# A change to a kernel

A Trainium2 kernel in raw Bass. Each change is traced through the code before it is run; then its result is given, and at the end why.

## The inputs

From the reference program:

~~~python
kernel_name = 'mk_prb_d4_jaxref_r8_629be7'
~~~

The reference program's inputs, by name, type and shape:

~~~text
L0_attn_x: float32 [4, 256, 512]
L0_attn_wq: float32 [512, 512]
L0_attn_wk: float32 [512, 512]
L0_attn_wv: float32 [512, 512]
L0_attn_wo: float32 [512, 512]
L0_ffn_gate_qweight: int32 [64, 1376]
L0_ffn_gate_scales: float32 [4, 1376]
L0_ffn_gate_qzeros: int32 [4, 172]
L0_ffn_gate_g_idx: int32 [512]
L0_ffn_up_qweight: int32 [64, 1376]
L0_ffn_up_scales: float32 [4, 1376]
L0_ffn_up_qzeros: int32 [4, 172]
L0_ffn_up_g_idx: int32 [512]
L0_ffn_down_qweight: int32 [172, 512]
L0_ffn_down_scales: float32 [10, 512]
L0_ffn_down_qzeros: int32 [10, 64]
L0_ffn_down_g_idx: int32 [1376]
L1_attn_w_qkv: float32 [768, 512]
L1_attn_b_qkv: float32 [768]
L1_attn_w_o: float32 [512, 512]
L1_attn_b_o: float32 [512]
L1_ffn_W_gate: float32 [1376, 512]
L1_ffn_W_up: float32 [1376, 512]
L1_ffn_W_down: float32 [512, 1376]
L2_attn_Wq: float32 [512, 4096]
L2_attn_bq: float32 [4096]
L2_attn_Wk: float32 [512, 4096]
L2_attn_bk: float32 [4096]
L2_attn_Wv: float32 [512, 4096]
L2_attn_bv: float32 [4096]
L2_attn_Wo: float32 [4096, 512]
L2_attn_bo: float32 [512]
L2_attn_gq: float32 [4096]
L2_attn_gk: float32 [4096]
L2_ffn_w1: float32 [1376, 512]
L2_ffn_w3: float32 [1376, 512]
L2_ffn_w2: float32 [512, 1376]
L2_ffn_lora_A1: float32 [16, 512]
L2_ffn_lora_B1: float32 [1376, 16]
L2_ffn_lora_A3: float32 [16, 512]
L2_ffn_lora_B3: float32 [1376, 16]
L2_ffn_lora_A2: float32 [16, 1376]
L2_ffn_lora_B2: float32 [512, 16]
L3_attn_wq_w: float32 [512, 512]
L3_attn_wq_b: float32 [512]
L3_attn_wk_w: float32 [16, 512]
L3_attn_wk_b: float32 [16]
L3_attn_wv_w: float32 [16, 512]
L3_attn_wv_b: float32 [16]
L3_attn_wo_w: float32 [512, 512]
L3_attn_wo_b: float32 [512]
L3_ffn_w1: float32 [1792, 512]
L3_ffn_w1_scale: float32 [14, 4]
L3_ffn_w3: float32 [1792, 512]
L3_ffn_w3_scale: float32 [14, 4]
L3_ffn_w2: float32 [512, 1792]
L3_ffn_w2_scale: float32 [4, 14]
~~~

## The kernel

This version passes the check below. Parts that the changes do not touch are left out, as marked.

~~~python
from contextlib import ExitStack
import numpy as np
import concourse.bass as bass
from concourse import mybir
P = 128
BATCH, SEQ, D = 4, 256, 512
TOK = BATCH * SEQ
HALF = 512
NH = TOK // HALF
KT = D // P
SLOTS = 4
HEADS, HD = 32, 16
HPC = P // HD
QC = HEADS // HPC
# ... lines 15 to 17 left out
F0 = 1376
# ... lines 19 to 23 left out
LORA = 2.0
RANK = 16
# ... lines 26 to 33 left out
I32 = mybir.dt.int32
ALU = mybir.AluOpType
ACT = mybir.ActivationFunctionType
AX = mybir.AxisListType
C_ID, C_MEAN, C_MEAN2, C_ROT0, C_ROT1 = 0, 128, 256, 384, 512
C_MASK = 640
# ... lines 40 to 46 stand in the diff
    c[:, C_MEAN:C_MEAN + P] = 1.0 / D
    c[:, C_MEAN2:C_MEAN2 + P] = 1.0 / INNER2
    for p in range(P):
        h, d = p - p % HD, p % HD
        if d < HD // 2:
# ... lines 52 to 58 left out
    c[:, C_MASK:C_MASK + P] = np.where(np.arange(P)[:, None] >= np.arange(P)[None], 0.0, MASKED)
    c[np.arange(P), C_PAIR + np.arange(P) // HD % 2] = 1.0 / np.sqrt(np.float32(HD))
    freq = (1.0 / 10000.0 ** (np.arange(0, HD, 2, dtype=np.float32) / HD)).astype(np.float32)
    ang = np.outer(np.arange(SEQ, dtype=np.float32), freq).astype(np.float32)
    half = ang[:, np.arange(P) % (HD // 2)].T
    pair = ang[:, (np.arange(P) % HD) // 2].T
# ... lines 65 to 70 stand in the diff
class Signal:
    def __init__(self, sem):
        self.sem = sem
        self.count = 1
    def reserve(self, n):
        base = self.count
        self.count += n
        return base
class Stage:
    norm = None
    heads = None
def build(nc, t, out):
    ctx = ExitStack()
    with ctx:
        def sb(name, shape, dt=F32):
            return ctx.enter_context(nc.sbuf_tensor(name, shape, dt))
        signals = []
        def sig(name):
            signals.append(Signal(ctx.enter_context(nc.semaphore(name))))
            return signals[-1]
        cst = sb("cst", [P, C_WIDTH])
        shift = sb("shift", [P, 1], I32)
        ident = cst[:, C_ID:C_ID + P]
# ... lines 94 to 106 left out
        nat = sb("nat", [P, SLOTS, D])
        w_hi = sb("w_hi", [P, SLOTS, D], F32R)
        w_lo = sb("w_lo", [P, SLOTS, D], F32R)
        arena_at = nc.sbuf_base
        def arena(*tensors):
            with ExitStack() as own:
                made = [own.enter_context(nc.sbuf_tensor(n, s, *(dt or [F32]))) for n, s, *dt in tensors]
            assert nc.sbuf_base == arena_at
            return made
        F11, F14 = -(-F0 // P), F3 // P
        x_nat, = arena(("x_nat", [P, TOK // P, D]))
        cen, sq, inv = arena(("cen", [P, KT, TOK]), ("sq", [P, KT, TOK]), ("inv", [P, TOK]))
        ROWS_DOWN = slice(64, 64 + GROUPS_DOWN)
        h0_hi, h0_lo, sgf0, hot, hot_d, packed, zero, scale, deq, zero_d, scale_d = arena(
            ("h0_hi", [P, F11, TOK], F32R), ("h0_lo", [P, F11, TOK], F32R), ("sgf0", [P, 2, NH, HALF]),
            ("hot", [P, F0]), ("hot_d", [P, F0]), ("packed", [P, F0 // PACK], I32),
            ("zero", [P, F0]), ("scale", [P, F0]), ("deq", [P, 2, D]),
            ("zero_d", [P, D]), ("scale_d", [P, D]))
# ... lines 125 to 133 stand in the diff
        STACK = P // ST
        PAIRS = HPC // 2
        WIDE = 64
        def rows_width(n_v):
            return TOK // P * n_v * HPC * VW + WIDE - VW
        at_k, km0_hi, km0_lo, at_rows, at_p, at_pt, at_on, at_small, q0_hi, q0_lo, qs0, ks0, qs1, ks1 = arena(
# ... lines 140 to 144 left out
        _, _, km0, _, _, _, _, _, _, _, at_q, at_v = arena(
# ... lines 146 to 149 left out
        st_hi, st_q, st_qs, st_ks, st_rows, st_p, st_pt, st_on, st_small = arena(
# ... lines 151 to 153 left out
        _, st_lo, _, st_k, km_hi, km_lo, _, _, _, _, st_v = arena(
# ... lines 155 to 159 left out
        heads0, heads1 = Stage(), Stage()
# ... lines 161 to 169 left out
        rms, ssq, raw2, sq2, rms_rows = arena(
            ("rms", [P, 2, TOK]), ("ssq", [P, 2, TOK]), ("raw2", [P, SLOTS, TOK]), ("sq2", [P, SLOTS, TOK]),
            ("rms_rows", [P, 2, TOK // P]))
        (rms_, qk_raw, qk_hi, qk_lo, val2, p2, pt2, bv2, o2_hi, o2_lo, wo_nat, wo_hi, wo_lo, small2) = arena(
# ... lines 174 to 181 left out
        acc = [[bank[2], bank[3]], [bank[4], bank[5]]]
        qk_dram = nc.dram_tensor("qk_scratch", (H2, 2, P, TOK), F32).ap()
        phase = ctx.enter_context(nc.semaphore("phase"))
        begun = ctx.enter_context(nc.semaphore("begun"))
        x_in = sig("x_in")
# ... lines 187 to 194 stand in the diff
        turned = sig("turned")
        unpacked = sig("unpacked")
        centred = sig("centred")
        dequant = sig("dequant")
        hi = sig("hi")
# ... lines 200 to 228 left out
        stack_in = [[sig(f"stack{slot}_{pair}_in") for pair in range(HPC // 2)] for slot in range(2)]
# ... lines 230 to 256 left out
        STAGES = ["start", "up0", "down0", "in0", "prep0", "att0", "wo0",
                  "up1", "down1", "in1", "prep1", "att1", "wo1",
                  "up2", "down2", "qk2", "rms2", "att2",
# ... lines 260 to 265 left out
        def bcast(ap, n):
            return ap.unsqueeze(1).broadcast_to([ap.shape[0], n, ap.shape[1]])
        def tail_bcast(ap, n):
            return ap.unsqueeze(2).broadcast_to([ap.shape[0], ap.shape[1], n])
        def at(half):
            return slice(half * HALF, (half + 1) * HALF)
        def plan_chunks(n, mode, per_slot):
            s = Stage()
            s.n, s.mode = n, mode
            s.lo0, s.hi0, s.used0 = lo.reserve(n), hi.reserve(n), used.reserve(n)
            s.turned0 = turned.reserve(n if mode != "direct" else 0)
            s.scaled0 = scaled.reserve(n if mode == "scaled" else 0)
# ... lines 278 to 296 left out
        def pool_scale(pool, s, i, j, w, factors):
            pool.wait_ge(loaded[j].sem, loaded_count(s, i, j))
            v = nat[:, j, 0:w].rearrange("p (k c) -> p k c", c=P)
            nc.gpsimd.tensor_tensor(v, v, tail_bcast(factors, P), ALU.mult).then_inc(scaled.sem, 1)
        def pe_turn(pe, s, i, j, views, adapter=None):
            if s.mode == "scaled":
                pe.wait_ge(scaled.sem, s.scaled0 + i + 1)
            else:
                pe.wait_ge(loaded[j].sem, loaded_count(s, i, j))
            pe.wait_ge(lo.sem, s.lo0 + before(i, 2))
            for k, v in enumerate(views):
                rows, width = v.shape[0], v.free_size()
                to = turn_bank[j % 2][0:width, k * P:k * P + rows]
# ... lines 310 to 322 left out
        def dve_dequant(dve, s, i, j, parts):
            dve.wait_ge(loaded[j].sem, loaded_count(s, i, j))
# ... lines 325 to 346 left out
        def act_hi(act, s, i, j, parts):
            if s.mode == "direct":
                act.wait_ge(loaded[j].sem, loaded_count(s, i, j))
# ... lines 350 to 354 left out
            src = chunk_source(s, j)
# ... lines 356 to 358 left out
        def dve_lo(dve, s, i, j, parts):
            dve.wait_ge(hi.sem, s.hi0 + i + 1)
            src = chunk_source(s, j)
# ... lines 362 to 364 left out
        def pe_chunk(pe, s, i, j, rows, rhs, to, first=True, last=True, norm=None):
# ... lines 366 to 388 left out
        def sp_start(sp):
            def get(into, dst, src):
                sp.dma_start(dst, src, allow_slow_non_contiguous=True).then_inc(into.sem, 16)
# ... lines 392 to 395 left out
            sp.wait_ge(cleared.sem, 2)
# ... lines 397 to 402 left out
        def sp_columns(sp):
            def get(dst, src):
                sp.dma_start(dst, src, allow_slow_non_contiguous=True).then_inc(cols_in.sem, 16)
# ... lines 406 to 427 left out
        def pe_start(pe, s):
            pe.wait_ge(cst_in.sem, cst_in.count)
            pe.wait_ge(x_in.sem, x_in.count)
# ... lines 431 to 439 left out
        def dve_start(dve):
# ... lines 441 to 444 left out
            ins.then_inc(cleared.sem, 1)
            dve.wait_ge(cst_in.sem, cst_in.count)
            dve.wait_ge(tables_in.sem, tables_in.count)
            dve_tables(dve, tables_gate)
        def act_start(act, s):
            act.wait_ge(cst_in.sem, cst_in.count)
# ... lines 451 to 473 left out
        def sp_end(sp, s):
# ... lines 475 to 477 left out
            sp.wait_ge(io.sem, io.count + 16 * (TOK // P))
# ... lines 479 to 500 left out
        def dve_norm(dve, s, before=None, opening=None):
            for half, k in TILES:
                dve.wait_ge(step_a.sem, s.a0 + half + 1)
                nc.vector.tensor_tensor(cen[:, k, at(half)], xT[:, k, at(half)], acc[0][half][:, :], ALU.subtract)\
                  .then_inc(step_b.sem, 1)
            if before:
                before()
            for half in range(NH):
                dve.wait_ge(step_c.sem, s.c0 + NH * KT + half + 1)
                nc.vector.reciprocal(inv[:, at(half)], inv[:, at(half)]).then_inc(step_d.sem, 1)
                dve.wait_ge(step_d.sem, s.d0 + (KT + 1) * half + 1)
                for k in range(KT):
                    nc.vector.tensor_tensor(cen[:, k, at(half)], cen[:, k, at(half)], inv[:, at(half)], ALU.mult)\
                      .then_inc(step_d.sem, 1)
                if half == 0:
                    if opening:
                        opening()
                    low_norm(dve, s, half)
# ... lines 519 to 524 left out
        def act_norm(act, s, opening=None):
            for n, (half, k) in enumerate(TILES):
# ... lines 527 to 539 left out
        def plan_up(width, mode, dmas, gate, up, h, sgf, spread=None, adapters=False, scales=None):
            nf = -(-width // P)
            s = plan_chunks(2 * nf, mode, dmas)
            s.nf, s.width, s.gate, s.up, s.h, s.sg, s.hf = nf, width, gate, up, h, sgf[:, 0], sgf[:, 1]
            s.spread, s.adapters, s.scales = spread, adapters, scales
            s.half00 = half0.reserve(2 * nf)
            s.gate0, s.up0 = gate_read.reserve(2 * nf), up_read.reserve(2 * nf)
            s.hhi0, s.hlo0 = h_hi_done.reserve(2 * nf), h_lo_done.reserve(2 * nf)
# ... lines 548 to 565 left out
        def up_cols(s, ft):
            if isinstance(ft, int):
                return slice(ft * P, min((ft + 1) * P, s.width))
            return bass.ds(ft * P, P)
        def sp_up(sp, s, opening=False):
            def load(i, j, ft):
                sp_slot(sp, s, i)
                w = (s.gate, s.up)[j % 2]
                if s.mode == "dequant":
                    cols = up_cols(s, ft)
# ... lines 576 to 578 left out
                    for x in range(PACK):
                        sp.dma_start(v[x:P:PACK, :, 0:n], w.rearrange("(k r) c -> r k c", r=words)[:, :, cols])\
                          .then_inc(loaded[j].sem, 16)
                else:
                    rows = up_cols(s, ft)
                    n = rows.stop - rows.start if isinstance(rows, slice) else P
                    sp.dma_start(nat[0:n, j, :], w[rows, :]).then_inc(loaded[j].sem, 16)
            up_rounds(sp, s, load, lambda i, j, ft: None, opening, LEAD_LOAD)
        def pe_up(pe, s, opening=False):
            def ahead(i, j, ft):
                if s.mode == "dequant":
                    pe_spread(pe, s, i, j, slice(0, P), hot, (zero, scale), D * (j % 2), [(k, P) for k in range(KT)],
                              up_cols(s, ft))
# ... lines 592 to 599 stand in the diff
                pe_chunk(pe, s, i, j, [P] * KT, xn, acc[j % 2], norm=s.norm if j == 0 else None)
            up_rounds(pe, s, ahead, work, opening)
        def act_up(act, s, opening=False):
            def work(i, j, ft):
                for half in range(NH):
                    if j % 2 == 0:
                        if half == 0:
                            act.wait_ge(half0.sem, s.half00 + i + 1)
                            act.wait_ge(up_read.sem, s.up0 + 2 * ft)
# ... lines 609 to 611 left out
                    else:
                        act.wait_ge(up_read.sem, s.up0 + 2 * ft + half + 1)
                        nc.scalar.activation(s.h[0][:, bass.ds(ft, 1), at(half)].rearrange("p o c -> p (o c)"),
                                             s.hf[:, half, :], ACT.Copy).then_inc(h_hi_done.sem, 1)
            up_rounds(act, s, lambda i, j, ft: act_hi(act, s, i, j, ALL), work, opening)
        def dve_up(dve, s, opening=False):
            def ahead(i, j, ft):
                if s.mode == "dequant":
                    dve_dequant(dve, s, i, j, ALL)
                dve_lo(dve, s, i, j, ALL)
            def work(i, j, ft):
                if j % 2 == 0:
                    return
                for half in range(NH):
                    if half == 0:
                        dve.wait_ge(half0.sem, s.half00 + i + 1)
                        dve.wait_ge(h_lo_done.sem, s.hlo0 + 2 * ft)
                    else:
                        dve.wait_ge(used.sem, s.used0 + i + 1)
                    dve.wait_ge(gate_read.sem, s.gate0 + 2 * ft + half + 1)
                    nc.vector.tensor_tensor(s.hf[:, half, :], s.sg[:, half, :], acc[1][half][:, :], ALU.mult)\
                      .then_inc(up_read.sem, 1)
            up_rounds(dve, s, ahead, work, opening)
        def pool_up(pool, s, opening=False):
            def ahead(i, j, ft):
                if s.scales is not None:
                    pool_scale(pool, s, i, j, D, s.scales[:, j % 2, bass.ds(ft, 1), :].rearrange("p o k -> p (o k)"))
            def work(i, j, ft):
                if j % 2 == 0:
                    return
                for half in range(NH):
                    pool.wait_ge(h_hi_done.sem, s.hhi0 + 2 * ft + half + 1)
                    o = [x[:, bass.ds(ft, 1), at(half)].rearrange("p o c -> p (o c)") for x in s.h]
# ... lines 645 to 647 left out
        def plan_proj(chunks, mode, n_tiles, rhs, engine):
            s = plan_chunks(len(chunks), mode, [len(c["loads"]) for c in chunks])
            s.chunks, s.n_tiles, s.rhs, s.engine = chunks, n_tiles, rhs, engine
            s.half00 = half0.reserve(n_tiles)
            s.out0 = out_read.reserve(2 * n_tiles)
            return s
# ... lines 654 to 660 left out
        def sp_proj(sp, s, opening=False):
            def load(i, j, c):
                sp_slot(sp, s, i)
                for dst, src in c["loads"]:
                    sp.dma_start(dst(j), src).then_inc(loaded[j].sem, 16)
            proj_order(s, load, lambda i, j, c: None, opening, LEAD_LOAD)
        def pe_proj(pe, s, opening=False):
            def ahead(i, j, c):
                if s.mode == "dequant":
# ... lines 670 to 676 stand in the diff
                    pe.wait_ge(out_read.sem, s.out0 + 2 * (c["tile"] - 1))
                pe_chunk(pe, s, i, j, c["rows"], lambda k, half: s.rhs(c["k0"] + k, half, c["rows"][k]),
                         acc[c["tile"] % 2], c["first"], c["last"], s.norm if i == 0 else None)
                if s.heads and i >= 1:
                    pe_heads(pe, s, i - 1)
# ... lines 682 to 689 left out
        def act_proj(act, s, opening=False):
            def work(i, j, c):
                if s.engine != "act" or not c["last"]:
                    return
                for half in range(NH):
                    sums_ready(act, s, i, c["tile"], half)
                    dst, b, factor = c["to"](half)
                    n = dst.shape[0]
                    nc.scalar.activation(dst, acc[c["tile"] % 2][half][0:n, :], ACT.Identity,
                                         bias=0.0 if b is None else b, scale=factor).then_inc(out_read.sem, 1)
# ... lines 700 to 705 left out
        def dve_proj(dve, s, opening=False):
# ... lines 707 to 710 left out
            def work(i, j, c):
# ... lines 712 to 717 left out
                for half in range(NH):
# ... lines 719 to 721 left out
                    if c.get("bias") is None:
                        ins = nc.vector.tensor_tensor(x, a, x, ALU.add)
                    else:
                        ins = nc.vector.scalar_tensor_tensor(x, a, c["bias"], x, ALU.add, ALU.add)
# ... lines 726 to 741 left out
        def rows_chunk(w, r0, k0=0, **more):
            return dict(loads=[(slot(slice(0, P), slice(0, D)), w[r0:r0 + P, :])], parts=ALL, rows=[P] * KT,
                        views=nat_views(KT), first=True, last=True, k0=k0, **more)
# ... lines 745 to 747 left out
        def h_of(h):
            return lambda k, half, rows: (h[0][0:rows, k, at(half)], h[1][0:rows, k, at(half)])
        def down_chunks(w, width, scales=None, adapter=None):
            found = []
            nf = -(-width // P)
            for m in range(-(-w.shape[0] // P)):
                for kts in split_kts(nf):
                    a, b = kts[0] * P, min((kts[-1] + 1) * P, width)
                    last = b - kts[-1] * P
                    n = len(kts)
                    r = min(P, w.shape[0] - m * P)
                    c = dict(loads=[(slot(slice(0, r), slice(0, b - a)), w[m * P:m * P + r, a:b])],
                             parts=whole(n, last), rows=[P] * (n - 1) + [last], views=nat_views(n, last=last),
                             first=a == 0, last=b == width, k0=kts[0], tile=m)
                    if scales is not None:
                        c["scales"] = scales[:, m, kts[0]:kts[0] + n]
                    if adapter is not None:
                        c["adapter"] = ([adapter[0][:, k * P:min((k + 1) * P, width)] for k in kts],
                                        adapter[1][:, m * P:(m + 1) * P])
                    found.append(c)
            return found
        def packed_down_chunks(w, width):
# ... lines 770 to 772 left out
            for m in range(KT):
                for kts in split_kts(nf):
# ... lines 775 to 777 left out
                    for x in range(PACK):
                        for k0, n_k, rows in ((0, n if last == P else n - 1, P), (n - 1, 1 if last < P else 0, last)):
                            if n_k:
                                r0 = (kts[0] + k0) * words
                                r1 = r0 + n_k * words if rows == P else r0 + rows // PACK
                                dst = (lambda j, x=x, k0=k0, n_k=n_k, rows=rows:
                                       nat[x:rows:PACK, j, k0 * P:(k0 + n_k) * P].bitcast(I32)
                                       .rearrange("r (k c) -> r k c", c=P))
                                src = w[r0:r1, m * P:(m + 1) * P].rearrange("(k r) c -> r k c", k=n_k)
# ... lines 787 to 792 left out
        def dve_tables(dve, s):
            def chain(ins):
                s.count += 1
                ins.then_inc(step_b.sem, 1)
                dve.wait_ge(step_b.sem, s.count)
            g, n_in, width = s.rows, s.n_in, s.width
# ... lines 799 to 812 left out
        def plan_tables(rows, name, hots, first, n_in, width, tmp, zeros=zero, scales=scale):
# ... lines 814 to 861 left out
        def dve_heads(dve, proj, i):
            s = proj.heads
            x, c = s.chunks[i]
            for half in range(NH):
# ... lines 866 to 872 left out
                elif s.rope:
# ... lines 874 to 878 left out
                    nc.vector.tensor_tensor(rot, seqs(bank[6 + n % 2][:, :]),
                                            bcast(cst[:, s.rope[1]:s.rope[1] + SEQ], 2), ALU.mult).then_inc(step_b.sem, 1)
# ... lines 881 to 884 left out
        def pool_heads(pool, proj):
# ... lines 886 to 889 left out
            for i, (x, c) in enumerate(s.chunks):
                for n in range(NH * i, min(NH * (i + 1), s.turned)):
                    pool.wait_ge(step_a.sem, s.a0 + n + 1)
                    v = seqs(x[:, c, at(n % NH)])
                    nc.gpsimd.tensor_tensor(v, v, bcast(cst[:, s.rope[0]:s.rope[0] + SEQ], 2), ALU.mult)\
# ... lines 895 to 902 left out
        def chunk_and_seq(s, c):
            return (c // 2, c % 2) if s.m is heads0 else (c % QC, c // QC)
        def plan_att(m, split):
            s = Stage()
            n = BATCH * ALL_STEPS
            s.m, s.split = m, split
            s.sr, s.mx, s.ex, s.pr, s.pc, s.pv = (x.reserve(n) for x in (
                s_ready, max_done, exp_done, pt_ready, pt_copied, pv_done))
            s.on, s.tr, s.th, s.tl, s.sm = (x.reserve(BATCH * QC) for x in (o_normed, ot_ready, ot_hi, ot_lo, small))
            if m is heads0:
                s.loads = (2 * STACK, 2 * STACK)
                s.per = 2 * 2 * STACK
                s.u0 = unit_split.reserve(3 * (UNITS - 2))
# ... lines 916 to 918 left out
            total = [UNITS // 2 * n if m is heads0 else n + s.per for n in s.loads]
            s.si = [[x.reserve(16 * n) for x in stack_in[slot]] for slot, n in enumerate(total)]
# ... lines 921 to 937 left out
        def sp_units(sp, s):
            f = s.split
            for u in range(UNITS):
# ... lines 941 to 951 left out
                _, qh, ql = q_parts(f, u)
# ... lines 953 to 955 left out
        def pool_units(pool, s):
            for u in range(2, UNITS):
# ... lines 958 to 961 left out
                n = s.u0 + 3 * (u - 2)
                nc.gpsimd.tensor_tensor(km0[:, slot], bcast(at_k[:, c, at(half)], 2),
                                        tail_bcast(cst[:, C_PAIR:C_PAIR + 2], HALF), ALU.mult).then_inc(unit_split.sem, 1)
                pool.wait_ge(unit_split.sem, n + 1)
                nc.gpsimd.tensor_copy(km0_hi[:, slot], km0[:, slot]).then_inc(unit_split.sem, 1)
# ... lines 967 to 973 stand in the diff
            for b in range(BATCH):
                if b == 0:
                    sp_k_split(sp, s, 0)
                    for pair in range(PAIRS):
                        keys(0, pair)
                if b == 1:
                    sp_k_split(sp, s, 1)
                    for pair in range(PAIRS):
# ... lines 982 to 993 stand in the diff
            s.heads_in, s.m = heads, heads.m
            s.hi0 = split_hi.reserve(len(s.m.split_k) + len(SPLIT_Q))
            s.k0 = k_split.reserve(len(s.m.split_k))
            s.q0 = [x.reserve(len(SPLIT_Q) // 2) for x in q_split]
            q = list(range(len(SPLIT_Q)))
            if s.m is heads0:
# ... lines 1000 to 1007 left out
        def q_parts(s, n):
            c, half = SPLIT_Q[n]
            hi, lo = s.m.hi[:, c, at(half)], s.m.lo[:, c, at(half)]
            if s.m is heads0 and n == 0:
                hi, lo = q0_hi[:, :], q0_lo[:, :]
            return s.m.q[:, c, at(half)], hi, lo
        def act_split(act, s, parts):
            for x in parts:
# ... lines 1016 to 1018 left out
                else:
                    high, low, k, i, tile = s.m.split_k[x[1]]
                    ins = nc.scalar.activation(high, k, ACT.Copy, scale=cst[:, C_PAIR + i:C_PAIR + i + 1])
# ... lines 1022 to 1026 left out
        def dve_split(dve, s, parts):
            for x in parts:
# ... lines 1029 to 1031 left out
                else:
                    high, low, k, i, tile = s.m.split_k[x[1]]
                    dve.wait_ge(split_hi.sem, s.hi0 + s.order.index(x) + 1)
                    nc.vector.scalar_tensor_tensor(low, k, cst[:, C_PAIR + i:C_PAIR + i + 1], high.bitcast(F32),
                                                   ALU.mult, ALU.subtract).then_inc(k_split.sem, 1)
# ... lines 1037 to 1045 left out
        def seq_tokens(s, it, c):
            return bass.ds((2 * it + chunk_and_seq(s, c)[1]) * SEQ, SEQ)
        def pe_att(pe, s):
            def body(it):
                def scores(n):
# ... lines 1051 to 1057 left out
                    first = seq == 0 if s.m is heads0 else chunk == 0
                    slot = chunk % 2 if s.m is heads0 else seq
                    unit = chunk // 2 if s.m is heads0 else 0
                    products = []
                    for pair in range(h // 2, (h + nh) // 2):
                        if first and part < 2:
                            pe.wait_ge(stack_in[slot][pair].sem,
                                       s.si[slot][pair] + 16 * s.loads[slot] * (unit + 1) + 16 * s.per * it)
                        if s.m is heads0:
                            queries = unit_qs[slot][:, pair, seq * SEQ + qt * P:seq * SEQ + (qt + 1) * P]
                            at_keys = unit_ks[slot][:, pair, :, seq * SEQ:seq * SEQ + keys]
                        else:
                            queries = st_qs[:, slot, chunk, pair, qt * P:(qt + 1) * P]
                            at_keys = st_ks[:, pair, :, bass.ds((2 * it + seq) * SEQ, keys)]
                        products.append((o[:, 2 * pair - h:2 * pair - h + 2, :], queries, at_keys))
                    for to, queries, at_keys in products:
                        nc.tensor.matmul(to, queries, at_keys, start=True, stop=False)
                        mm = nc.tensor.matmul(to[:, :, qt * P:keys], ident16[:, :], bcast(mask16[:, :], to.shape[1]),
# ... lines 1076 to 1192 left out
        def sp_qk2(sp, s, opening=False):
            def load(i, j, h):
                sp_slot(sp, s, i)
                w = t["L2_attn_W" + "qk"[j % 2]].rearrange("(k p) n -> p k n", p=P)
                sp.dma_start(nat[:, j, :].rearrange("p (k c) -> p k c", c=P), w[:, :, bass.ds(h * P, P)])\
                  .then_inc(loaded[j].sem, 16)
# ... lines 1199 to 1203 left out
            for j in range(SLOTS) if not opening else ():
                sp.wait_ge(stored[j].sem, stored[j].count)
# ... lines 1206 to 1222 left out
        def dve_qk2(dve, s, opening=False):
# ... lines 1224 to 1227 left out
            def work(i, j, h):
                for half in range(NH):
# ... lines 1230 to 1232 left out
                    nc.vector.tensor_scalar(raw2[:, j, at(half)], acc[j % 2][half][:, :],
                                            cols2[:, j % 2, bass.ds(h, 1)], cols2[:, 3 + j % 2, bass.ds(h, 1)],
                                            ALU.add, ALU.mult).then_inc(raw_done[j % 2].sem, 1)
            up_rounds(dve, s, ahead, work, opening)
        def pool_qk2(pool, s, opening=False):
            def work(i, j, h):
                for half in range(NH):
# ... lines 1240 to 1242 left out
                    nc.gpsimd.tensor_tensor(v, v, sq2[:, j, at(half)], ALU.add).then_inc(ssq_done.sem, 1)
# ... lines 1244 to 1277 left out
        def dve_rms(dve, s):
# ... lines 1279 to 1284 left out
            nc.vector.tensor_scalar(q, q, float(1.0 / np.sqrt(HD2)), None, ALU.mult).then_inc(step_c.sem, 1)
# ... lines 1286 to 1328 left out
        def sp_att2(sp, s):
            def load_wv(g):
                for k in range(KT):
                    sp.wait_ge(lo.sem, s.lo0 + KT * g - KT + k + 1 if not isinstance(g, int) or g > 0 else s.lo0)
                    sp.dma_start(nat[:, k, :], t["L2_attn_Wv"][k * P:(k + 1) * P, bass.ds(g * GRP2 * HD2, GRP2 * HD2)])\
                      .then_inc(loaded[k].sem, 16)
            def load_wo(g, m):
                if not isinstance(g, int) or g > 0:
                    sp.wait_ge(wo_lo_done.sem, s.wl + KT * (g - 1) + m + 1)
                sp.dma_start(wo_nat[:, m, :].rearrange("p (k c) -> p k c", c=P),
                             t["L2_attn_Wo"].rearrange("(h p) n -> p h n", p=P)
                             [:, bass.ds(GRP2 * g, GRP2), m * P:(m + 1) * P]).then_inc(wo_in[m].sem, 16)
            def load_qk(g, e):
# ... lines 1342 to 1344 left out
                half, x, _ = place(2 * e)
# ... lines 1346 to 1364 left out
        def pe_att2(pe, s):
            def scores(g, n):
                i = GSTEPS * g + n
                _, x, b = place(n)
# ... lines 1369 to 1444 left out
        def act_att2(act, s, opening=False):
# ... lines 1446 to 1477 left out
            def split_wv(g, ks, done):
                for k in ks:
                    act.wait_ge(loaded[k].sem, s.load0[k] + 16 * g + 16)
                    if real(g - 1, GROUPS2):
                        act.wait_ge(*done)
# ... lines 1483 to 1511 left out
        def dve_att2(dve, s, opening=False):
            def norm(g, n):
# ... lines 1514 to 1517 left out
                nc.vector.tensor_tensor(p2[:, n % 4, :, :], p2[:, n % 4, :, :], tail_bcast(small2[:, n % 4, 4:6], SEQ),
                                        ALU.mult).then_inc(norm_done.sem, 1)
# ... lines 1520 to 1523 left out
            def low_part(g, n):
# ... lines 1525 to 1527 left out
                nc.vector.scalar_tensor_tensor(o2_lo[:, half, x, v], bank[4 + n % 2][:, 0:SEQ], bv2[:, x:x + 1],
                                               o2_hi[:, half, x, v].bitcast(F32), ALU.add, ALU.subtract)\
# ... lines 1530 to 1537 left out
            def add(g, n):
                half, m = wo_place(2 + n // 2)
                dve.wait_ge(wo_done.sem, s.wd + 8 * g - 6 + n // 2 + 1)
                nc.vector.tensor_tensor(xT[:, m, at(half)], bank[6 + m % 2][:, :], xT[:, m, at(half)], ALU.add)\
                  .then_inc(out_read.sem, 1)
            def split(hi_sem, count, hi_part, lo_part, src, lo_sem):
                dve.wait_ge(hi_sem, count)
                nc.vector.tensor_tensor(lo_part, src, hi_part.bitcast(F32), ALU.subtract).then_inc(lo_sem, 1)
# ... lines 1546 to 1548 left out
            def body(g):
                for n in range(GSTEPS):
                    i = GSTEPS * g + n
                    if n == 2 and real(g, GROUPS2):
                        if real(g - 1, GROUPS2):
                            dve.wait_ge(o_lo_done.sem, s.ol + GSTEPS * g)
                        nc.vector.tensor_scalar(bv2[:, :], cols2[:, 2, bass.ds(GRP2 * g, GRP2)], 0.0, None, ALU.add)\
# ... lines 1556 to 1567 left out
                    if n % 2 == 0 and real(8 * g - 6 + n // 2, s.o):
                        add(g, n)
# ... lines 1570 to 1579 left out
        def pool_att2(pool, s):
            def scale_qk(g, e):
                q = 8 * g + e
                pool.wait_ge(qk_in[e % 2].sem, s.qi[e % 2] + 64 * g + 16 * (e // 2 + 1))
                half, _, _ = place(2 * e)
                v = qk_raw[:, e % 2, :, :]
                nc.gpsimd.tensor_tensor(v, v, rms[:, :, at(half)], ALU.mult).then_inc(qk_scaled.sem, 1)
# ... lines 1587 to 1589 left out
                                        ALU.subtract).then_inc(qk_lo_done.sem, 1)
            def body(g):
                for e in range(8):
                    if real(8 * g + e + 1, s.q):
                        scale_qk(g + (e + 1) // 8, (e + 1) % 8)
# ... lines 1595 to 1618 stand in the diff
            return lambda k, half, rows: (m.hi[:, k, at(half)], m.lo[:, k, at(half)])
        def dest(x, c, b=None, factor=1.0):
            return lambda half: (x[:, c, at(half)], b, factor)
        def qkv0():
            found = []
            for x, name in ((at_k, "wk"), (at_q, "wq"), (at_v, "wv")):
                for c in range(QC):
                    found.append(rows_chunk(t[f"L0_attn_{name}"], c * P, tile=len(found), to=dest(x, c)))
            return found
        def qkv1():
            w = t["L1_attn_w_qkv"]
            k, v = (rows_chunk(w, D + n * P, tile=tile, to=dest(x, 0, bias1[:, QC + n:QC + n + 1]))
                    for n, x, tile in ((0, heads1.k, 0), (1, heads1.v, QC + 1)))
            found = [k]
            for c in range(QC):
                q = rows_chunk(w, 0, tile=1 + c, to=dest(heads1.q, c, bias1[:, c:c + 1]))
                q["loads"] = [(slot(slice(kv * HD, (kv + 1) * HD), slice(0, D)),
# ... lines 1636 to 1638 left out
        def qkv3():
            w = t["L3_attn_wq_w"]
            q = [rows_chunk(w, c * P, tile=1 + c, to=dest(heads1.q, c, bias3[:, c:c + 1])) for c in range(QC)]
            kv = []
            for n, x, tile, name in ((0, heads1.k, 0, "wk"), (1, heads1.v, QC + 1, "wv")):
                c = rows_chunk(w, 0, tile=tile, to=dest(x, 0, bias3[:, QC + n:QC + n + 1]))
                c["loads"] = [(slot(slice(r * HD, (r + 1) * HD), slice(0, D)), t[f"L3_attn_{name}_w"]) for r in range(DUP)]
                kv.append(c)
            return [kv[0]] + q + [kv[1]]
        def wo(w, b=None, by_key_head=False):
            found = []
            for m in range(KT):
                c = rows_chunk(w, m * P, tile=m)
                if b is not None:
                    c["bias"] = b[:, QC + 2 + m:QC + 3 + m]
                if by_key_head:
                    src = w[m * P:(m + 1) * P, :].rearrange("p (v c d) -> p c v d", c=QC, d=HD)
                    c["loads"] = [(lambda j, n=n: nat[:, j, n * P:(n + 1) * P].rearrange("p (v d) -> p v d", d=HD),
                                   src[:, n, :, :]) for n in range(QC)]
# ... lines 1658 to 1660 left out
        tables_gate = plan_tables(slice(0, GROUPS_UP), "gate", hot, 0, D, F0, sgf0[:, :, :, :].rearrange("p a b c -> p (a b c)"))
        norms = [plan_norm()]
        tables_up = plan_tables(slice(32, 32 + GROUPS_UP), "up", hot, D, D, F0, tables_gate.tmp)
        tables_down = plan_tables(ROWS_DOWN, "down", hot_d, 0, F0, D, tmp_down, zero_d, scale_d)
        up0 = plan_up(F0, "dequant", PACK, t["L0_ffn_gate_qweight"], t["L0_ffn_up_qweight"], (h0_hi, h0_lo), sgf0)
        down0 = plan_proj(packed_down_chunks(t["L0_ffn_down_qweight"], F0), "dequant", KT, h_of((h0_hi, h0_lo)), "dve")
        in0 = plan_proj(qkv0(), "turn", 3 * QC, rhs_xn, "act")
        split0 = plan_split(plan_heads(in0, heads0, (C_COS0, C_SIN0, C_ROT0)))
        att0 = plan_att(heads0, split0)
        wo0 = plan_proj(wo(t["L0_attn_wo"]), "turn", KT, rhs_out(heads0), "dve")
        norms.append(plan_norm())
        up1 = plan_up(F0, "turn", 1, t["L1_ffn_W_gate"], t["L1_ffn_W_up"], (h1_hi, h1_lo), sgf1)
        down1 = plan_proj(down_chunks(t["L1_ffn_W_down"], F0), "turn", KT, h_of((h1_hi, h1_lo)), "dve")
        in1 = plan_proj(qkv1(), "turn", QC + 2, rhs_xn, "act")
# ... lines 1675 to 1683 stand in the diff
        norms.append(plan_norm())
        up3 = plan_up(F3, "scaled", 1, t["L3_ffn_w1"], t["L3_ffn_w3"], (h3_hi, h3_lo), sgf3, scales=wscale)
        down3 = plan_proj(down_chunks(t["L3_ffn_w2"], F3, scales=wscale2), "scaled", KT, h_of((h3_hi, h3_lo)), "dve")
        in3 = plan_proj(qkv3(), "turn", QC + 2, rhs_xn, "act")
        split3 = plan_split(plan_heads(in3, heads1, None))
        att3 = plan_att(heads1, split3)
        wo3 = plan_proj(wo(t["L3_attn_wo_w"], bias3), "turn", KT, rhs_out(heads1), "dve")
        end = plan_end()
        for n, first in enumerate((up0, up1, up2, up3)):
            first.norm = norms[n]
        block = ctx.enter_context(nc.Block())
        @block.sync
        def _(sp):
# ... lines 1697 to 1702 left out
            sp_proj(sp, down0)
            sp_proj(sp, in0, True)
            sp_proj(sp, in0)
            sp_units(sp, att0)
            sp_proj(sp, wo0, True)
# ... lines 1708 to 1723 stand in the diff
            sp_proj(sp, down2)
            sp_qk2(sp, qk2, True)
            sp_qk2(sp, qk2)
            join(sp, "qk2")
            sp_att2(sp, att2)
# ... lines 1729 to 1734 left out
            sp_att(sp, att3)
# ... lines 1736 to 1739 left out
        def _(pe):
# ... lines 1741 to 1743 left out
            pe_norm(pe, norms[0])
            pe.wait_ge(step_b.sem, tables_up.done)
            pe_up(pe, up0, True)
            pe_up(pe, up0)
            pe.wait_ge(step_b.sem, tables_down.done)
# ... lines 1749 to 1762 left out
            pe_norm(pe, norms[1])
# ... lines 1764 to 1772 left out
            pe_att(pe, att1)
            pe_proj(pe, wo1, True)
            barrier(pe, "att1")
            pe_proj(pe, wo1)
            barrier(pe, "wo1")
            pe_norm(pe, norms[2])
            pe_up(pe, up2, True)
            pe_up(pe, up2)
            pe_proj(pe, down2, True)
            barrier(pe, "up2")
            pe_proj(pe, down2)
            pe_qk2(pe, qk2, True)
            barrier(pe, "down2")
# ... lines 1786 to 1792 left out
            pe_norm(pe, norms[3])
# ... lines 1794 to 1810 left out
        def _(act):
# ... lines 1812 to 1830 left out
            act.wait_ge(cols_in.sem, cols_in.count)
# ... lines 1832 to 1844 left out
            act_att(act, att1)
            act_proj(act, wo1, True)
            barrier(act, "att1")
            act_proj(act, wo1)
            barrier(act, "wo1")
            act_norm(act, norms[2], lambda: act_up(act, up2, True))
            act_up(act, up2)
            act_proj(act, down2, True)
            barrier(act, "up2")
            act_proj(act, down2)
            act_qk2(act, qk2, True)
            barrier(act, "down2")
# ... lines 1857 to 1865 left out
            act_norm(act, norms[3])
# ... lines 1867 to 1883 left out
        def _(dve):
# ... lines 1885 to 1887 left out
            dve_norm(dve, norms[0], lambda: dve_tables(dve, tables_up))
            dve_up(dve, up0, True)
            dve_tables(dve, tables_down)
            dve_up(dve, up0)
# ... lines 1892 to 1898 left out
            dve_split(dve, split0, split0.late)
# ... lines 1900 to 1904 left out
            dve_up(dve, up1, True)
            barrier(dve, "wo0")
            dve_norm(dve, norms[1])
            dve_up(dve, up1)
# ... lines 1909 to 1914 left out
            barrier(dve, "in1")
            dve_split(dve, split1, split1.late)
            barrier(dve, "prep1")
            dve_att(dve, att1)
            dve_proj(dve, wo1, True)
# ... lines 1920 to 1927 stand in the diff
            dve_proj(dve, down2)
            dve_qk2(dve, qk2, True)
            barrier(dve, "down2")
            dve_qk2(dve, qk2)
            barrier(dve, "qk2")
# ... lines 1933 to 1937 left out
            dve_up(dve, up3, True)
            barrier(dve, "att2")
            dve_norm(dve, norms[3])
            dve_up(dve, up3)
# ... lines 1942 to 1958 left out
        def _(pool):
# ... lines 1960 to 1963 left out
            pool_norm(pool, norms[0])
# ... lines 1965 to 1970 left out
            barrier(pool, "in0")
            pool_split(pool, split0, split0.late)
            barrier(pool, "prep0")
            pool_units(pool, att0)
            barrier(pool, "att0")
# ... lines 1976 to 1982 stand in the diff
            barrier(pool, "down1")
            pool_proj(pool, in1)
# ... lines 1985 to 1991 stand in the diff
            pool_up(pool, up2)
            barrier(pool, "up2")
            pool_proj(pool, down2)
            barrier(pool, "down2")
            pool_qk2(pool, qk2)
# ... lines 1997 to 2001 left out
            pool_norm(pool, norms[3])
# ... lines 2003 to 2015 left out
def kernel(**inputs):
# ... lines 2017 to 2020 left out
    cst, shift = constants()
    for name, a in (*inputs.items(), ("cst", cst), ("shift", shift)):
        arrays[f"in_{name}"] = a = np.ascontiguousarray(a)
        t[name] = nc.dram_tensor(f"in_{name}", a.shape, mybir.dt.from_np(a.dtype), kind="ExternalInput").ap()
    out = nc.dram_tensor("out", (BATCH, SEQ, D), F32, kind="ExternalOutput").ap()
    build(nc, t, out)
    return run_bass_kernel_spmd(nc, [arrays], core_ids=[0]).results[0]["out"]
~~~

## The check

Each version is built for the chip and then run in the instruction-level simulator with its race detector on. The run must end, and the outputs must be finite and agree with the reference within bounds. A version can fail by a data race, a semaphore race, a deadlock, NaN or inf, wrong values, a read of memory that it has not written, or a refusal by the build. The simulator fills memory that was never written with NaN and refuses most reads of bytes that still belong to an earlier tile.

## Change 1, to the kernel above

~~~diff
--- before.py
+++ after.py
@@ -40,7 +40,10 @@
 C_COS0, C_SIN0, C_COS1, C_SIN1 = 776, 1032, 1288, 1544
 C_IDX = 1800
 C_PAIR = 1802
-C_WIDTH = 1804
+C_LORA = 1804
+C_WIDTH = 1808
+LORA_PARTS = ((1, 1, 2, 2, 3, 1), (1, 2, 1, 2, 1, 3))
+LORA_ROWS = RANK * 6
 def constants():
     c = np.zeros((P, C_WIDTH), np.float32)
     c[:, C_ID:C_ID + P] = np.eye(P)
@@ -65,6 +68,10 @@
     c[:, C_COS0:C_COS0 + SEQ], c[:, C_SIN0:C_SIN0 + SEQ] = np.cos(half), np.sin(half)
     c[:, C_COS1:C_COS1 + SEQ], c[:, C_SIN1:C_SIN1 + SEQ] = np.cos(pair), np.sin(pair)
     c[:, C_IDX] = np.arange(P)
+    for side, kinds in enumerate(LORA_PARTS):
+        kind = np.repeat(np.array(kinds), RANK)
+        c[0:LORA_ROWS, C_LORA + 2 * side] = -1.0 * (kind >= 2)
+        c[0:LORA_ROWS, C_LORA + 2 * side + 1] = -1.0 * (kind >= 3)
     shift = np.zeros((P, 1), np.int32)
     shift[:, 0] = (np.arange(P) % PACK) * (32 // PACK)
     return c, shift
@@ -125,9 +132,11 @@
         _, _, tmp_down = arena(("h0", [P, F11, TOK]), ("h0_first", [P, F11 - 2, TOK]), ("tmp_down", [P, 2 * TOK]))
         h1_hi, h1_lo, sgf1 = arena(
             ("h1_hi", [P, F11, TOK], F32R), ("h1_lo", [P, F11, TOK], F32R), ("sgf1", [P, 2, NH, HALF]))
-        h2_hi, h2_lo, sgf2, a13, a2, b2, _, b13 = arena(
+        LORA_W = F11 * P
+        h2_hi, h2_lo, sgf2, a2st, _, bst, ast, b2st, lora_f = arena(
             ("h2_hi", [P, F11, TOK], F32R), ("h2_lo", [P, F11, TOK], F32R), ("sgf2", [P, 2, NH, HALF]),
-            ("a13", [RANK, 2, D]), ("a2", [RANK, F0]), ("b2", [RANK, D]), ("pad2", [P, 1696]), ("b13", [RANK, 2, F11 * P]))
+            ("a2st", [P, F0], BF16), ("pad2", [P, 3584]), ("bst", [P, 2, LORA_W], BF16),
+            ("ast", [P, 2, D], BF16), ("b2st", [P, D], BF16), ("lora_f", [LORA_ROWS, LORA_W]))
         h3_hi, h3_lo, sgf3 = arena(
             ("h3_hi", [P, F14, TOK], F32R), ("h3_lo", [P, F14, TOK], F32R), ("sgf3", [P, 2, NH, HALF]))
         ST = 2 * HD
@@ -187,8 +196,9 @@
         cst_in = sig("cst_in")
         tables_in = sig("tables_in")
         cols_in = sig("cols_in")
-        adapters_in = [sig("adapters13_in"), sig("adapters2_in")]
-        adapters_scaled = sig("adapters_scaled")
+        adapter_in = sig("adapter_in")
+        adapter_spread = sig("adapter_spread")
+        adapter_split = sig("adapter_split")
         cleared = sig("cleared")
         loaded = [sig(f"loaded{j}") for j in range(SLOTS)]
         scaled = sig("scaled")
@@ -592,8 +602,8 @@
                 else:
                     adapter = None
                     if s.adapters:
-                        pe.wait_ge(adapters_scaled.sem, 2)
-                        adapter = ([a13[:, j % 2, k * P:(k + 1) * P] for k in range(KT)], b13[:, j % 2, bass.ds(ft * P, P)])
+                        pe.wait_ge(adapter_split.sem, adapters[2].done)
+                        adapter = ([ast[:, j % 2, k * P:(k + 1) * P] for k in range(KT)], bst[:, j % 2, bass.ds(ft * P, P)])
                     pe_turn(pe, s, i, j, [nat[:, j, k * P:(k + 1) * P] for k in range(KT)], adapter)
             def work(i, j, ft):
                 pe.wait_ge((gate_read, up_read)[j % 2].sem, (s.gate0, s.up0)[j % 2] + 2 * ft)
@@ -670,7 +680,7 @@
                     pe_spread(pe, s, i, j, ROWS_DOWN, hot_d, (zero_d, scale_d), 0, c["kts"], c["cols"])
                 elif s.mode != "direct":
                     if "adapter" in c:
-                        pe.wait_ge(adapters_scaled.sem, 3)
+                        pe.wait_ge(adapter_split.sem, adapters[4].done)
                     pe_turn(pe, s, i, j, c["views"](j), c.get("adapter"))
             def work(i, j, c):
                 if c["first"] and c["tile"] >= 2:
@@ -967,7 +977,7 @@
                 pool.wait_ge(unit_split.sem, n + 2)
                 nc.gpsimd.tensor_tensor(km0_lo[:, slot], km0[:, slot], km0_hi[:, slot].bitcast(F32), ALU.subtract)\
                   .then_inc(unit_split.sem, 1)
-        def sp_att(sp, s):
+        def sp_att(sp, s, adapters=None):
             def keys(half, pair):
                 high, low = km[half]
                 sp_stack(sp, s, half, st_ks[:, pair, :, at(half)], (high, high, low, low), pair)
@@ -982,12 +992,23 @@
                         sp.wait_ge(stack_in[0][pair].sem, s.si[0][pair] + s.loads[0] * 16)
                     for pair in range(PAIRS):
                         keys(1, pair)
+                if b == 2 and adapters:
+                    sp_adapter_spread(sp, adapters[0])
+                    sp_adapter_load(sp, adapters[1])
+                if b == 3 and adapters:
+                    sp_adapter_spread(sp, adapters[1])
+                    sp_adapter_load(sp, adapters[2])
+                    sp_adapter_spread(sp, adapters[2])
                 if b >= 2:
                     sp.wait_ge(s_ready.sem, s.sr + ALL_STEPS * (b - 1))
                 sp_q_split(sp, s, [n for n in range(len(SPLIT_Q)) if SPLIT_Q[n][1] == b * SEQ // HALF])
                 qh, ql = (x[:, :, b * SEQ:(b + 1) * SEQ] for x in (s.m.hi, s.m.lo))
                 for pair in range(PAIRS):
                     sp_stack(sp, s, b % 2, st_qs[:, b % 2, :, pair], (qh, ql, qh, ql), pair)
+            if adapters:
+                for n in (3, 4):
+                    sp_adapter_load(sp, adapters[n])
+                    sp_adapter_spread(sp, adapters[n])
         SPLIT_Q = [(c, half) for half in range(NH) for c in range(QC)]
         def plan_split(heads):
             s = Stage()
@@ -1595,24 +1616,51 @@
                     if real(8 * g + e, s.q):
                         split_qk(g, e)
             groups(pool, body)
-        def sp_adapters_up(sp):
-            sp.wait_ge(cleared.sem, 3)
-            for n, name in enumerate(("B1", "B3")):
-                sp.dma_start(b13[:, n, 0:F0], t[f"L2_ffn_lora_{name}"].rearrange("o r -> r o"), allow_slow_non_contiguous=True)\
-                  .then_inc(adapters_in[0].sem, 16)
-                adapters_in[0].count += 16
-        def sp_adapters(sp):
-            for n, dst, src in ((0, a13[:, 0, :], t["L2_ffn_lora_A1"]), (0, a13[:, 1, :], t["L2_ffn_lora_A3"]),
-                                (1, a2[:, :], t["L2_ffn_lora_A2"]), (1, b2[:, :], t["L2_ffn_lora_B2"].rearrange("o r -> r o"))):
-                sp.dma_start(dst, src, allow_slow_non_contiguous=True).then_inc(adapters_in[n].sem, 16)
-                adapters_in[n].count += 16
-        def pool_adapters(pool):
-            nc.gpsimd.memset(b13[:, :, :], 0.0).then_inc(cleared.sem, 1)
-        def dve_adapters(dve, n):
-            a = (a13, a2)[n]
-            v = a[:, :, :] if n == 0 else a[:, :]
-            dve.wait_ge(adapters_in[n].sem, adapters_in[n].count)
-            nc.vector.tensor_scalar(v, v, LORA, None, ALU.mult).then_inc(adapters_scaled.sem, 1)
+        def plan_adapter(src, to, side):
+            s = Stage()
+            s.src, s.to, s.side = src, to, side
+            s.in0, s.spread0 = adapter_in.reserve(16 * len(src)), adapter_spread.reserve(16 * 5)
+            s.ops = 7 + side
+            s.split0 = adapter_split.reserve(s.ops)
+            s.done = s.split0 + s.ops
+            s.loaded, s.spread = s.in0 + 16 * len(src), s.spread0 + 16 * 5
+            return s
+        def sp_adapter_load(sp, s):
+            if s is adapters[0]:
+                sp.wait_ge(cleared.sem, 3)
+            sp.wait_ge(adapter_split.sem, s.split0)
+            for at0, width, w in s.src:
+                sp.dma_start(lora_f[0:RANK, at0:at0 + width], w, allow_slow_non_contiguous=True).then_inc(adapter_in.sem, 16)
+        def sp_adapter_spread(sp, s):
+            sp.wait_ge(adapter_in.sem, s.loaded)
+            width = s.to.shape[1]
+            for x in range(1, 6):
+                sp.dma_start(lora_f[x * RANK:(x + 1) * RANK, 0:width], lora_f[0:RANK, 0:width]).then_inc(adapter_spread.sem, 16)
+        def pool_adapter(pool, s):
+            width = s.to.shape[1]
+            v, to = lora_f[0:LORA_ROWS, 0:width], s.to[0:LORA_ROWS, :]
+            first, second = (cst[0:LORA_ROWS, C_LORA + 2 * s.side + x:C_LORA + 2 * s.side + x + 1] for x in range(2))
+            if s is adapters[0]:
+                pool.wait_ge(cleared.sem, 3)
+            pool.wait_ge(adapter_spread.sem, s.spread)
+            n = s.split0
+            if s.side == 1:
+                nc.gpsimd.tensor_scalar(v, v, LORA, None, ALU.mult).then_inc(adapter_split.sem, 1)
+                n += 1
+                pool.wait_ge(adapter_split.sem, n)
+            nc.gpsimd.tensor_copy(to, v).then_inc(adapter_split.sem, 1)
+            for mask in (first, second):
+                pool.wait_ge(adapter_split.sem, n + 1)
+                nc.gpsimd.tensor_scalar(to, to, mask, None, ALU.mult).then_inc(adapter_split.sem, 1)
+                pool.wait_ge(adapter_split.sem, n + 2)
+                nc.gpsimd.tensor_tensor(v, v, to, ALU.add).then_inc(adapter_split.sem, 1)
+                pool.wait_ge(adapter_split.sem, n + 3)
+                nc.gpsimd.tensor_copy(to, v).then_inc(adapter_split.sem, 1)
+                n += 3
+        def pool_adapters_clear(pool):
+            nc.gpsimd.memset(bst[:, :, :], 0.0)
+            nc.gpsimd.memset(ast[:, :, :], 0.0)
+            nc.gpsimd.memset(b2st[:, :], 0.0).then_inc(cleared.sem, 1)
         def rhs_xn(k, half, rows):
             return xn_hi[:, k, at(half)], xn_lo[:, k, at(half)]
         def rhs_out(m):
@@ -1675,9 +1723,15 @@
         split1 = plan_split(plan_heads(in1, heads1, (C_COS1, C_SIN1, C_ROT1)))
         att1 = plan_att(heads1, split1)
         wo1 = plan_proj(wo(t["L1_attn_w_o"], bias1, True), "turn", KT, rhs_out(heads1), "dve")
+        adapters = [plan_adapter([(0, F0, t["L2_ffn_lora_B1"].rearrange("o r -> r o"))], bst[:, 0, 0:F0], 0),
+                    plan_adapter([(0, F0, t["L2_ffn_lora_B3"].rearrange("o r -> r o"))], bst[:, 1, 0:F0], 0),
+                    plan_adapter([(0, D, t["L2_ffn_lora_A1"]), (D, D, t["L2_ffn_lora_A3"])],
+                                 ast[:, :, :].rearrange("p a b -> p (a b)"), 1),
+                    plan_adapter([(0, D, t["L2_ffn_lora_B2"].rearrange("o r -> r o"))], b2st[:, :], 0),
+                    plan_adapter([(0, F0, t["L2_ffn_lora_A2"])], a2st[:, :], 1)]
         norms.append(plan_norm())
         up2 = plan_up(F0, "turn", 1, t["L2_ffn_w1"], t["L2_ffn_w3"], (h2_hi, h2_lo), sgf2, adapters=True)
-        down2 = plan_proj(down_chunks(t["L2_ffn_w2"], F0, adapter=(a2, b2)), "turn", KT, h_of((h2_hi, h2_lo)), "dve")
+        down2 = plan_proj(down_chunks(t["L2_ffn_w2"], F0, adapter=(a2st, b2st)), "turn", KT, h_of((h2_hi, h2_lo)), "dve")
         qk2 = plan_qk2()
         rms2 = plan_rms()
         att2 = plan_att2()
@@ -1708,16 +1762,15 @@
             sp_proj(sp, wo0)
             sp_up(sp, up1, True)
             sp_up(sp, up1)
-            sp_adapters_up(sp)
+            sp_adapter_load(sp, adapters[0])
             sp_proj(sp, down1, True)
             sp_proj(sp, down1)
             sp_proj(sp, in1, True)
             sp_proj(sp, in1)
-            sp_att(sp, att1)
+            sp_att(sp, att1, adapters)
             sp_proj(sp, wo1, True)
             sp_proj(sp, wo1)
             join(sp, "wo1")
-            sp_adapters(sp)
             sp_up(sp, up2, True)
             sp_up(sp, up2)
             sp_proj(sp, down2, True)
@@ -1920,8 +1973,7 @@
             barrier(dve, "att1")
             dve_proj(dve, wo1)
             barrier(dve, "wo1")
-            dve_norm(dve, norms[2], lambda: dve_adapters(dve, 0), lambda: dve_up(dve, up2, True))
-            dve_adapters(dve, 1)
+            dve_norm(dve, norms[2], None, lambda: dve_up(dve, up2, True))
             dve_up(dve, up2)
             dve_proj(dve, down2, True)
             barrier(dve, "up2")
@@ -1976,7 +2028,7 @@
             pool_proj(pool, wo0)
             barrier(pool, "wo0")
             pool_norm(pool, norms[1])
-            pool_adapters(pool)
+            pool_adapters_clear(pool)
             pool_up(pool, up1)
             barrier(pool, "up1")
             pool_proj(pool, down1)
@@ -1985,7 +2037,12 @@
             barrier(pool, "in1")
             pool_split(pool, split1, split1.late)
             barrier(pool, "prep1")
+            for n in range(4):
+                pool_adapter(pool, adapters[n])
             barrier(pool, "att1")
+            nc.gpsimd.memset(a2st[:, :], 0.0).then_inc(cleared.sem, 1)
+            pool.wait_ge(cleared.sem, 4)
+            pool_adapter(pool, adapters[4])
             pool_proj(pool, wo1)
             barrier(pool, "wo1")
             pool_norm(pool, norms[2])
~~~

### Trace

1. Hunks in order.
 - Constants: `C_WIDTH` goes 1804 to 1808, with four mask columns and `LORA_ROWS` = 96.
 - Arena: `a13`, `a2`, `b2`, `b13` give way to `a2st`, `bst`, `ast`, `b2st` (BF16) and `lora_f` (fp32).
 - Semaphores: three removed, three added.
 - `pe_up` and `pe_proj`: new waits and new adapter operands into `pe_turn`.
 - `sp_att`: adapter loads and spreads at b == 2, b == 3 and after the loop.
 - Helpers: `plan_adapter`, `sp_adapter_load`, `sp_adapter_spread`, `pool_adapter`, `pool_adapters_clear`.
 - Plans, and the SP, DVE and Pool streams.

2. Constants. `np.repeat` of six kinds by RANK 16 gives 96 entries for rows 0:96, so the shapes match. Columns 1804..1807 hold side 0 first/second, then side 1 first/second. `pool_adapter` reads `C_LORA + 2 * s.side + x`, the same layout. The DMA that fills `cst` is left out; `cst` is sized by `C_WIDTH`.

3. Layout in bytes from the arena base. Each h2 half is 11*1024*4 = 45056 and `sgf2` is 8192, so the first three end at 98304. `a2st` ends at 101056, `pad2` at 115392, `bst` (2*1408*2) at 121024, `ast` at 123072, `b2st` at 124096, `lora_f` at 129728. Formerly `b13` took 116736..128000. The h0 arena already reaches at least 129200 if PACK is 8. Growth is at most 528 bytes there plus 16 in `cst`; the whole total cannot be formed because most permanent tensors and the attention arenas are left out. Nine names are unpacked from nine tensors.

4. Does anything live overlap `bst` through `lora_f` during layer 1? h1 and `sgf1` end at 98304. The layer-1 attention arena (`st_hi` onwards) is left out. The old `b13` was live over 116736..128000 on partitions 0..15 through that same phase, so that range was free there. The extra slivers, 115392..116736 and 128000..129728, and the partitions above 15 cannot be checked from the printed lines. `a2st`, at 98304..101056, is cleared only after `barrier(pool, "att1")`, which shows that the layout treats the low part as attention memory and the part above the pad as free.

5. The `cleared` values. `Signal.count` begins at 1, and `sp_start` waits 2 after DVE's one increment. `pool_adapters_clear` raises it to 3, and the `a2st` memset to 4. Waits at 3 and 4 agree. Only the third memset increments: does its completion cover the first two? The Trainium skill's GPSIMD page says that a core starts its next instruction after its own share of the last, and completion needs all eight cores' writes drained. So every core has finished its shares of the first two memsets when the third completes, and the waits for `cleared` 3 close the order.

6. Counts of `adapter_split`. Side 0 has one copy plus two rounds of three, 7 operations; side 1 adds the LORA multiply, 8. With initial value 1, split0 is 1, 8, 15, 23, 30, and `done` is 8, 15, 23, 30, 38. For adapter 0: copy makes 2, the first wait is n+1 = 2; scalar makes 3, wait 3; add makes 4, wait 4; copy makes 5; n becomes 4, wait 5. The last copy makes 8 = done. For adapter 2, split0 is 15: the multiply makes 16, n = 16, wait 16, and the end is 23. All agree.

7. Can `lora_f` be overwritten while in use? `sp_adapter_load` waits for `s.split0`, the previous adapter's `done`, so every Pool access has ended. Loading adapter 0 waits `cleared` 3, which follows the wo0 barrier. `sp_adapter_spread` waits `s.loaded`: 17, 33, 65, 81, 97, with two DMAs for adapter 2. Each value is the full total and no later load can be in flight, since the next load waits for Pool, which waits for the spread. Spread totals step by 80, five DMAs. No partial count can satisfy a wait.

8. Are all bytes read written? Load covers 16 rows by width and the five spreads cover rows 16..95; Pool reads exactly 96 rows by that width. Adapter 2 joins two 512-wide loads into 1024, equal to the rearranged `ast`. PE reads all 128 rows and, for ft = 10, `bst` columns up to 1408; rows 96..127 and columns 1376..1407 are the memset's zeros. `b2st` and `a2st` are cleared whole as well. For the last tile `a2st` is cut at 1376, inside the tensor.

9. Arithmetic. `to` is bf16(v). Kind 1 has masks of -0, so v is kept and `to` returns to the first part. Kind 2 subtracts the first part and then holds the second. Kind 3 subtracts twice. The pairs are 11, 12, 21, 22, 31, 13, so their sum over 96 rows is the product to about fp32 accuracy. B tensors are side 0 and A tensors side 1, with LORA on the A side only, before the split, once per product.

10. Legality. Pool touches SBUF only, from partition 0. The mask scalars are fp32 [96, 1]. The mixed fp32 and bf16 add writes fp32. Both PE operands are BF16, K = 128, and the output is still fp32 PSUM. The body of `pe_turn` that issues the adapter matmul is left out; it took AP operands before, and it needs no change of output shape: 128 columns of A by 128 of B.

11. Deadlock? At b == 2 SP waits for load 0, issued long before, then for adapter 0's `done`. Pool reaches it after `barrier(pool, "prep1")`. The splits before that barrier depend on in1's results; the SP transfers for in1 are issued before `sp_att`, and nothing printed makes them need SP's b == 2 work. At b == 3 SP waits for adapter 1, whose spread was just issued, and so on. After the loop, load 3 waits 23, spread 3 lets Pool reach 30 and the att1 barrier; load 4 waits 30 and spread 4 precedes wo1's loads. Attention on PE can stall for SP's queries, and Pool needs PE there only through SP's `s_ready` waits, which ask for steps whose queries SP issued earlier. Pool then passes att1, clears `a2st` and ends at 38. No cycle appears.

12. Consumers. Up2 waits 23, which covers `bst` and `ast`. Down2 waits 38, covering `b2st` and `a2st`. The removed DVE scaling took its increments of `adapters_scaled` with it, and both users of that name are rewritten. `dve_norm` accepts `None` for `before`. Name `adapters` is bound in `build` before any engine body runs; `att3` passes none.

13. During up2, h2 and `sgf2` stop at 98304, below `a2st`. The norm buffers span only 36 KiB. After att1's barrier the `a2st` memset meets wo1, whose `rhs_out` reads `hi` and `lo`; their exact places are unprinted, though both are named among the first arena entries.

14. Forecast: no printed line leads to a fault. The riskiest new access is the DMA rewriting `lora_f`, closed by `sp.wait_ge(adapter_split.sem, s.split0)`. What remains is the unseen attention layout (a race) and the unseen space total (a refusal). A pass is the likelier result.

Verdict before the run: it passes the check (chance of passing: 75 in 100).

### Result

The version passed the check. It also gave the right result on a Trainium2 chip.

## Why change 1 passed

A near version was refused by the build:

~~~text
ValueError: I-19790: Engine Pool is invalid for TensorScalarPtr instruction. Must be DVE. A scalar_tensor_tensor runs only on the Vector engine (DVE), and the compiler refuses the program. Use nc.vector.scalar_tensor_tensor
  line 2083, in kernel: build(nc, t, out)
  line 2010, in build: @block.gpsimd
  line 2041, in _: pool_adapter(pool, adapters[n])
  line 1653, in pool_adapter: nc.gpsimd.scalar_tensor_tensor(v, to, first, v, ALU.mult, ALU.add).then_inc(adapter_split.sem, 1)
~~~

From that version to this one (the hunks that bear on the fault; 2 others are left out):

~~~diff
--- before.py
+++ after.py
@@ -1621,5 +1621,5 @@
             s.src, s.to, s.side = src, to, side
             s.in0, s.spread0 = adapter_in.reserve(16 * len(src)), adapter_spread.reserve(16 * 5)
-            s.ops = 5 + side
+            s.ops = 7 + side
             s.split0 = adapter_split.reserve(s.ops)
             s.done = s.split0 + s.ops
@@ -1650,12 +1650,12 @@
                 pool.wait_ge(adapter_split.sem, n)
             nc.gpsimd.tensor_copy(to, v).then_inc(adapter_split.sem, 1)
-            pool.wait_ge(adapter_split.sem, n + 1)
-            nc.gpsimd.scalar_tensor_tensor(v, to, first, v, ALU.mult, ALU.add).then_inc(adapter_split.sem, 1)
-            pool.wait_ge(adapter_split.sem, n + 2)
-            nc.gpsimd.tensor_copy(to, v).then_inc(adapter_split.sem, 1)
-            pool.wait_ge(adapter_split.sem, n + 3)
-            nc.gpsimd.scalar_tensor_tensor(v, to, second, v, ALU.mult, ALU.add).then_inc(adapter_split.sem, 1)
-            pool.wait_ge(adapter_split.sem, n + 4)
-            nc.gpsimd.tensor_copy(to, v).then_inc(adapter_split.sem, 1)
+            for mask in (first, second):
+                pool.wait_ge(adapter_split.sem, n + 1)
+                nc.gpsimd.tensor_scalar(to, to, mask, None, ALU.mult).then_inc(adapter_split.sem, 1)
+                pool.wait_ge(adapter_split.sem, n + 2)
+                nc.gpsimd.tensor_tensor(v, v, to, ALU.add).then_inc(adapter_split.sem, 1)
+                pool.wait_ge(adapter_split.sem, n + 3)
+                nc.gpsimd.tensor_copy(to, v).then_inc(adapter_split.sem, 1)
+                n += 3
         def pool_adapters_clear(pool):
             nc.gpsimd.memset(bst[:, :, :], 0.0)
~~~

The easiest place to break was the arithmetic in `pool_adapter`: multiply a bf16 part by a per-partition mask, add it to the fp32 rest, and do it on Pool. The near version did both in one instruction, `nc.gpsimd.scalar_tensor_tensor(v, to, first, v, ALU.mult, ALU.add)`. The build refused it at that line, and the message states the rule: a `scalar_tensor_tensor` runs only on the Vector engine.

This version uses two Pool instructions per mask, `nc.gpsimd.tensor_scalar(to, to, mask, None, ALU.mult)` and `nc.gpsimd.tensor_tensor(v, v, to, ALU.add)`, then the copy. The mask columns hold -1.0 or a negative zero, so the in-place product in `to` is exact.

The split adds one operation per mask, two per adapter, and `s.ops = 7 + side` follows: one copy plus two rounds of three, and one more for the LORA multiply. From a base of 1 the `done` values are 8, 15, 23, 30 and 38. Reuse of `lora_f` is ordered by `sp.wait_ge(adapter_split.sem, s.split0)`, which holds the next load until the previous adapter's last Pool operation is complete. PE reads the parts only after `adapters[2].done` and `adapters[4].done`. The run passed in the simulator and separately on the chip.

The trace in hindsight. Steps 6 and 7 cover the operation counts and the wait that guards `lora_f`, both of which recount correctly. One detail of step 10 is false: its "128 columns of A" does not hold for the last tile of down2, where `a2st` is cut at 1376 and gives 96 columns. Step 10 listed memory, start partition and dtypes, but did not ask which instruction kinds Pool accepts, the point on which the near version failed; its verdict there was right without that check. Steps 4 and 13 rested on the unprinted attention layout, step 3 on an unprinted space total, and step 10 on the unprinted body of `pe_turn`. The pass settles these for this program: it fits, no race was reported, and the adapter product is right.

To carry over. When arithmetic is moved to Pool, check each instruction kind for that engine, since by the build's message `scalar_tensor_tensor` runs only on the Vector engine. When one instruction is split in two, recount the semaphore reservation, here `s.ops`.
